# A change to a kernel

A Trainium2 kernel in raw Bass. Each change is traced through the code before it is run; then its result is given, and at the end why.

## The inputs

From the reference program:

~~~python
kernel_name = 'mk_gnn_resnorm_d4_gnn_r32_5e09a2'
~~~

The reference program's inputs, by name, type and shape:

~~~text
x: float32 [3125, 128]
src: int32 [50000]
dst: int32 [50000]
edge_attr_128: float32 [50000, 128]
L0_gnn_u: float32 [1, 64]
L0_gnn_W1a: float32 [256, 256]
L0_gnn_b1a: float32 [256]
L0_gnn_W1b: float32 [256, 256]
L0_gnn_b1b: float32 [256]
L0_gnn_W2a: float32 [384, 256]
L0_gnn_b2a: float32 [256]
L0_gnn_W2b: float32 [256, 128]
L0_gnn_b2b: float32 [128]
L1_gnn_W1: float32 [128, 128]
L1_gnn_att_src1: float32 [4, 32]
L1_gnn_att_dst1: float32 [4, 32]
L1_gnn_b1: float32 [128]
L1_gnn_W2: float32 [128, 128]
L1_gnn_att_src2: float32 [1, 128]
L1_gnn_att_dst2: float32 [1, 128]
L1_gnn_b2: float32 [128]
L2_gnn_Ws0: float32 [128, 256]
L2_gnn_Wn0: float32 [128, 256]
L2_gnn_b0: float32 [256]
L2_gnn_Ws1: float32 [256, 256]
L2_gnn_Wn1: float32 [256, 256]
L2_gnn_b1: float32 [256]
L2_gnn_Ws2: float32 [256, 128]
L2_gnn_Wn2: float32 [256, 128]
L2_gnn_b2: float32 [128]
L3_gnn_mlp_w: float32 [128, 128]
L3_gnn_mlp_b: float32 [128]
L3_gnn_scale: float32 [128]
~~~

## The kernel

This version passes the check below. Parts that the changes do not touch are left out, as marked.

~~~python
from contextlib import ExitStack
import concourse.bass as bass
from concourse import mybir
F32 = mybir.dt.float32
BF16 = mybir.dt.bfloat16
I32 = mybir.dt.int32
ALU = mybir.AluOpType
ACT = mybir.ActivationFunctionType
AX_X = mybir.AxisListType.X
P = 128
N_NODES, N_EDGES, D = 3125, 50000, 128
NB = -(-N_EDGES // P)
NT = 26
NODES = NT * P
S = NB + NT - 1
G = 4
PAIRS = 4
UNROLL = 4
NG = S // G
CH = 98
NCH = 4
BCH = S // 4
COLS = 416
NCOL = NODES // COLS
PAD_NODE = NODES - 1
RING_BLOCKS = 52
RING_GROUPS = RING_BLOCKS // G
NBG = -(-NB // G)
LAG = -(-(G - 1 + NT) // G)
NEG = -1.0e30
EPS = 1e-5
HEADS = 4
assert NG % (2 * PAIRS) == 0 and NG % UNROLL == 0 and UNROLL % 2 == 0 and S % (2 * G) == 0 and NCH * CH >= NB and NCOL * COLS == NODES and S <= 512 and NT * P > N_NODES + 1
assert RING_BLOCKS % G == 0 and RING_GROUPS > LAG + 1 and NB <= 8 * RING_BLOCKS
WEIGHTS = {"W1a": (2, 256), "W1bT": (2, 256), "W2a": (3, 256), "W2b": (2, 128), "gW1": (1, 128), "gW2": (1, 128),
           "gW1T": (1, 128), "gW2T": (1, 128), "att1": (1, 2), "att2": (1, 2), "b1b": (1, 2),
           "Ws0": (1, 256), "Wn0": (1, 256), "Ws1": (2, 256), "Wn1": (2, 256), "Ws2": (2, 128), "Wn2": (2, 128),
           "mlpT": (1, 128), "b2a": (1, 2), "sb0": (1, 2), "sb1": (1, 2)}
BIAS_ROWS = {"sb2": 128, "mlp_b": 128}
SPREAD_ROWS = {"b1a": 256, "b2b": 128, "gb1": 128, "gb2": 128, "scale": 128}
def offsets(sizes):
    at, out = 0, {}
# ... lines 43 to 46 left out
W_AT, W_COLS = offsets({k: c * n for k, (c, n) in WEIGHTS.items()})
B_AT, B_COLS = offsets(BIAS_ROWS)
R_AT, R_COLS = offsets(SPREAD_ROWS)
PASSES = ["mlp", "gat1", "gat2", "sage0", "sage1", "sage2", "pool"]
ROW = {"mlp": 256, "gat1": D + HEADS, "gat2": D + 1, "sage0": 128, "sage1": 256, "sage2": 128, "pool": 128}
SUMS = {"mlp": 2 * P + 1, "gat1": D + 2 * HEADS, "gat2": D + 2, "sage0": P, "sage1": 2 * P, "sage2": P, "pool": 2 * D}
SOFTMAX = {"gat1": (0, HEADS), "gat2": (1, 1), "pool": (2, 0)}
STAGES = [("tab0", 13, "dve"), ("Wc", 3, "dve"), ("att", 2, "dve"), ("mT", 14, "act"), ("flag", 7, "act"),
# ... lines 55 to 57 left out
FILLS = [(name, u, who) for name, n, who in STAGES for u in range(n)]
FIRST_FILL = {name: [f[0] for f in FILLS].index(name) for name, _, _ in STAGES}
RING = 4
TABLE_PARTS = 4
NPACK = -(-NT // 4)
TERMS = (384, 448)
def fills_read(upto, who):
    return sum(f[2] == who for f in FILLS[:upto])
def packs(per):
    return [list(range(a, min(a + per, NT))) for a in range(0, NT, per)]
SAGE = ["sage0", "sage1", "sage2"]
SQUARED = ["gat1", "gat2", "sage0", "sage1", "sage2", "pool"]
SUMMED_ON_DVE = ["mlp", "gat1", "gat2", "sage1", "pool"]
def ring_counts():
    out, had = {}, [0] * RING_GROUPS
    for k in SAGE:
        for j in range(NBG):
            had[j % RING_GROUPS] += 16 * min(G, NB - j * G)
            out[k, j] = had[j % RING_GROUPS]
    return out
RING_COUNT = ring_counts()
def program(nc, edges_i, src_blocks, ea_blocks, x_rows, xT_in, wpack, bpack, rpack, out):
    with ExitStack() as ctx:
        def sb(name, shape, dt=F32):
            return ctx.enter_context(nc.sbuf_tensor(name, shape, dt))
        def sem(name):
            return ctx.enter_context(nc.semaphore(name))
        table = {k: nc.dram_tensor(f"table_{k}", (NODES, ROW[k]), F32, kind="Internal").ap() for k in PASSES}
        neg_rows = nc.dram_tensor("neg_rows", (S, P), BF16, kind="Internal").ap()
        rel_rows = nc.dram_tensor("rel_rows", (S, P), BF16, kind="Internal").ap()
        ps = ctx.enter_context(nc.psum_tensor("ps", [P, 8, 512], F32))
# ... lines 89 to 91 left out
        h_sb = sb("h_sb", [P, NT, D + 2 * HEADS])
# ... lines 93 to 99 left out
        iota = sb("iota", [P, S])
# ... lines 101 to 103 left out
        dst_rel = sb("dst_rel", [P, S])
        last_rel = sb("last_rel", [P, S])
        tile_i = sb("tile_i", [1, S], I32)
        block_i = sb("block_i", [1, S], I32)
        slot_i = sb("slot_i", [1, S], I32)
        src_block = sb("src_block", [P, NB], I32)
        zeros = sb("zeros", [1, 512])
        adst = sb("adst", [P, NT, 3 * HEADS], BF16)
        Wc = sb("Wc", [P, 2, 256])
        bc = sb("bc", [1, 256])
        gcat = {"gat1": sb("gcat1", [P, D + 2 * HEADS]), "gat2": sb("gcat2", [P, D + 2])}
# ... lines 115 to 121 left out
        rows = sb("rows", [P, 2, G, 256])
        onehot = sb("onehot", [P, 2, G, P])
        ea_sb = sb("ea_sb", [P, 2, G, P])
        s_run = sb("s_run", [P, 2, G * P])
        w_run = sb("w_run", [P, 2, G * P])
        flat = big[:, :, :].rearrange("p a n -> p (a n)")
        def part_of_big(at, n):
            return flat[:, at:at + n]
        lo = 3 * NODES
        pre = part_of_big(lo, 2048).rearrange("p (b g f) -> p b g f", b=2, g=G)
        neg_part = part_of_big(lo + 2048, 2048).rearrange("p (b g f) -> p b g f", b=2, g=G)
        pos_part = part_of_big(lo + 4096, 2 * G * 257).rearrange("p (b g f) -> p b g f", b=2, g=G)
        rel_T = part_of_big(lo, 512).bitcast(BF16).rearrange("p (b n) -> p b n", b=2)
        logit = part_of_big(lo + 512, 1024).rearrange("p (b n) -> p b n", b=2)
        max_run = part_of_big(lo + 1536, 1028).rearrange("p (b n) -> p b n", b=2)
        gaps = part_of_big(lo + 2568, 2048).rearrange("p (b k n) -> p b k n", b=2, k=2)
        rise = part_of_big(lo + 4616, 1024).rearrange("p (b n) -> p b n", b=2)
        neg_b = part_of_big(lo + 5640, 512).bitcast(BF16).rearrange("p (b n) -> p b n", b=2)
        assert 5640 + 512 <= 2 * NODES and 4096 + 2 * G * 257 <= 2 * NODES
        rel_b = ea_sb[:, :, :, :].rearrange("p b g e -> p (b g e)")[:, 0:512].bitcast(BF16)\
            .rearrange("p (b n) -> p b n", b=2)
        edges_in = part_of_big(0, 2048).bitcast(I32)
# ... lines 144 to 158 left out
        def sum_rows(k):
            at = lo if k == "sage2" else 0
            return part_of_big(at, NT * SUMS[k]).rearrange("p (t f) -> p t f", t=NT)
        spare = big[:, 2, :]
        node_sums = ps[:, 0:7, :].rearrange("p a n -> p (a n)")[:, 0:NODES].rearrange("p (t f) -> p t f", t=NT)
        slot_f = s_run[0:1, 0, 0:S]
        over = s_run[0:1, 1, 0:S]
        big_rows = big[:, 3:5, :].rearrange("p a n -> p (a n)").rearrange("p (t f) -> p t f", t=NT)
        y_flat = y_sb[:, :, :].rearrange("p t f -> p (t f)")
        turned = y_flat[:, 0:2048].rearrange("p (b g f) -> p b g f", b=2, g=G)
# ... lines 169 to 171 left out
        def neg_node(m):
            return hidden[:, 0, m, :]
        def pos_node(m):
            return hidden[:, 1, m, :]
        def weight(name, c, m0=0, m=None):
            n = WEIGHTS[name][1]
            at = W_AT[name] + c * n + m0
            return w_sb[:, at:at + (n - m0 if m is None else m)]
# ... lines 180 to 186 left out
        def pick(t):
            return slice(t * P, (t + 1) * P)
# ... lines 189 to 199 left out
        sel_ready, cols_moved, rows_moved, tables_ready, rows_ready, rows_stored = (
            sem("sel_ready"), sem("cols_moved"), sem("rows_moved"), sem("tables_ready"), sem("rows_ready"),
            sem("rows_stored"))
        dve_link, act_link = sem("dve_link"), sem("act_link")
        fill_done, read_by = sem("fill_done"), {"act": sem("read_by_act"), "dve": sem("read_by_dve")}
        table_written = sem("table_written")
# ... lines 206 to 221 left out
        negative_ready, positive_ready = sem("negative_ready"), sem("positive_ready")
        agg_scaled = sem("agg_scaled")
        slots_ready, sums_read = sem("slots_ready"), sem("sums_read")
        ring_filled = [sem(f"ring_filled{q}") for q in range(RING_GROUPS)]
        src_loaded = sem("src_loaded")
        agg3_ready = sem("agg3_ready")
        out_written = sem("out_written")
        gathered = [sem("gathered0"), sem("gathered1")]
        idx_staged, pool_tick = sem("idx_staged"), sem("pool_tick")
        onehot_ready, summed, accumulated = sem("onehot_ready"), sem("summed"), sem("accumulated")
        ea_loaded = [sem("ea_loaded0"), sem("ea_loaded1")]
        edge_product, pre_ready, parts_ready, elu_ready = (
            sem("edge_product"), sem("pre_ready"), sem("parts_ready"), sem("elu_ready"))
# ... lines 235 to 243 left out
        def has(g, back=0):
            return not isinstance(g, int) or 0 <= g - back < NG
        def early(x, n):
            return isinstance(x, int) and x < n
        def slots(eng, slot, tail, head=2, tiles_of=None, ways=2):
            head = -(-head // UNROLL) * UNROLL
            def tiles(g, groups):
                if not tiles_of or not has(g, tiles_of[1]):
                    return [()] * groups
                values = step_values(tiles_of[0], tile_i, g - tiles_of[1], NT - 1, groups)
                return [(values[u * G:(u + 1) * G],) for u in range(groups)]
            for g in range(head):
                slot(g, g % ways, *tiles(g, 1)[0])
            with eng.Fori(head // UNROLL, NG // UNROLL) as i:
                values = tiles(i * UNROLL, UNROLL)
                for u in range(UNROLL):
                    slot(i * UNROLL + u, u % ways, *values[u])
            for g in range(NG, NG + tail):
                slot(g, g % ways, *tiles(g, 1)[0])
        def half(g, b):
            return g // 2 if isinstance(g, int) else (g - b) // 2
        def step_values(eng_type, ints, g, top, groups=1):
            return nc.values_load_multi_w_load_instructions(
                ints[0:1, bass.ds(g * G, groups * G)], engines=(eng_type,), min_val=0, max_val=top,
                skip_runtime_bounds_check_because="the merge path, counted on the chip, stays in the grid")[1]
        base = {k: NG * n for n, k in enumerate(PASSES)}
        def ring_of(k):
            at = {"sage0": 0, "sage1": 0, "sage2": 2 * NODES}[k]
            return part_of_big(at, RING_BLOCKS * ROW[k]).rearrange("p (r f) -> p r f", f=ROW[k])
        def loads_before(k):
            return sum(NG // 2 for p in PASSES[:PASSES.index(k)] if p not in SAGE)
        def sums_before(k):
            return G * NG * sum(p in SUMMED_ON_DVE for p in PASSES[:PASSES.index(k)])
        block = ctx.enter_context(nc.Block())
        @block.sync
        def _(sp):
            sp.dma_start(edges_in[0:CH, :], edges_i).then_inc(edges_loaded, 16)
            sp.dma_start(xT[:, :], xT_in).then_inc(x_loaded, 16)
            def write_parts(to, rows_sb, per, ready):
                units = packs(per)
# ... lines 284 to 296 left out
            def load_ea(g, b, freed, at):
                if not early(g, 2):
                    sp.wait_ge(freed, at + g - 1)
                for j, blk in enumerate(step_values(mybir.EngineType.SP, block_i, g, NB - 1)):
                    sp.dma_start(ea_sb[:, b, j, :], ea_blocks[bass.ds(blk, 1), :, :].rearrange("o p e -> p (o e)"))\
                      .then_inc(ea_loaded[b], 16)
# ... lines 303 to 307 left out
            low = big[:, 0:2, :].rearrange("p a n -> p (a n)").rearrange("p (t f) -> p t f", t=NT)
            write_table("mlp", wide, "tab0", 2, who="dve")
            sp.wait_ge(sel_ready, 1)
            slots(sp, lambda g, b: load_ea(g, b, edge_product, 0), 0)
            def softmax_rows(k):
                n, heads = SOFTMAX[k]
                sp.wait_ge(rows_stored, 128)
                sp.wait_ge(acc_zeroed, PASSES.index(k) + 1)
                def slot(s, b):
                    if has(s, 1):
                        if not early(s, 3):
                            sp.wait_ge(rise_ready, n * NG + s - 2)
                        load_rows_of(neg_rows, neg_b, neg_loaded, s - 1, 1 - b)
                    if has(s):
# ... lines 322 to 347 left out
        def _(pool):
# ... lines 349 to 351 left out
            def gather_pass(k, *freed):
                to, loaded = [rows[:, 0], rows[:, 1]], gathered
                n = len(to)
                staged = loads_before(k) // (NG // 2) * (NG // 2 + 1)
                def stage(pair, to):
                    pool.tensor_copy(idx_stage[:, to, :], src_idx[:, bass.ds(pair * 2 * G, 2 * G)])\
                        .then_inc(idx_staged, 1)
                def pair(p, par, peeled):
                    for b in range(2):
                        if not (peeled and p * 2 < n):
                            for read, read_at in freed:
                                pool.wait_ge(read, read_at + p * 2 + b - (n - 1))
                        if b == 0:
                            pool.wait_ge(idx_staged, staged + p + 1)
                            pool.sem_inc(pool_tick, 1)
                        else:
                            stage(p + 1, (par + 1) % PAIRS)
                        for j in range(G):
                            pool.indirect_dma_start(
                                to[(2 * par + b) % n][:, j, 0:ROW[k]], None, table[k],
                                bass.IndirectOffsetOnAxis(idx_stage[:, par, b * G + j:b * G + j + 1], 0))\
                                .then_inc(loaded[(2 * par + b) % n], 16)
                pool.wait_ge(table_written, 16 * TABLE_PARTS * (PASSES.index(k) + 1))
                if staged:
                    pool.wait_ge(idx_staged, staged)
                stage(0, 0)
                for p in range(PAIRS):
                    pair(p, p, True)
                with pool.Fori(1, NG // (2 * PAIRS)) as i:
                    for p in range(PAIRS):
                        pair(i * PAIRS + p, p, False)
            def gather_blocks(k):
                ring = ring_of(k)
                pool.wait_ge(table_written, 16 * TABLE_PARTS * (PASSES.index(k) + 1))
                for j in range(NBG):
                    if j >= RING_GROUPS:
                        pool.wait_ge(summed, base[k] + j - RING_GROUPS + LAG)
                    for block in range(j * G, min((j + 1) * G, NB)):
                        pool.indirect_dma_start(
                            ring[:, block % RING_BLOCKS, :], None, table[k],
                            bass.IndirectOffsetOnAxis(src_block[:, block:block + 1], 0))\
                            .then_inc(ring_filled[j % RING_GROUPS], 16)
            pool.wait_ge(src_loaded, 16)
            gather_pass("mlp", (pre_ready, 0))
            gather_pass("gat1", (leak_ready, 0), (taken, 0))
            gather_pass("gat2", (leak_ready, NG), (taken, NG))
            gather_blocks("sage0")
            gather_blocks("sage1")
            gather_blocks("sage2")
            gather_pass("pool", (taken, 2 * NG))
        @block.tensor
        def _(pe):
# ... lines 404 to 411 left out
            def fill(name, u):
                n = FIRST_FILL[name] + u
                if n >= RING:
                    who = FILLS[n - RING][2]
                    pe.wait_ge(read_by[who], fills_read(n - RING + 1, who))
                return ps[:, n % RING, :]
# ... lines 418 to 473 left out
                mm.then_inc(fill_done, 1)
            bank = fill("Wc", 2)
            for k in range(2):
                mm = pe.matmul(bank[0:1, 0:256], weight("b1b", 0, k, 1), weight("W2a", 1 + k),
                               start=(k == 0), stop=(k == 1))
            mm.then_inc(fill_done, 1)
            pe.wait_ge(att_built, 1)
            pe.matmul(fill("att", 0)[:, 0:2 * HEADS], weight("gW1T", 0), att_block[:, :], start=True, stop=True)\
              .then_inc(fill_done, 1)
            pe.matmul(fill("att", 1)[:, 0:2], weight("gW2T", 0), weight("att2", 0), start=True, stop=True)\
              .then_inc(fill_done, 1)
            def mlp_slot(g, b):
                if has(g):
                    if not early(g, 2):
                        pe.wait_ge(pre_ready, g - 1)
                    pe.wait_ge(ea_loaded[b], 16 * G * (half(g, b) + 1))
                    for j in range(G):
                        mm = pe.matmul(ps[:, 2 * b + j // 2, (j % 2) * 256:(j % 2) * 256 + 256], ea_sb[:, b, j, :],
                                       weight("W1a", 1), start=True, stop=True)
                    mm.then_inc(edge_product, 1)
                if has(g, 3):
                    pe.wait_ge(elu_ready, g - 2)
                    pe.wait_ge(onehot_ready, g - 2)
                    q = 1 - b
                    for j in range(G):
                        if has(g, 4):
                            pe.wait_ge(accumulated, G * (g - 4) + j + 1)
                        mm = pe.matmul(ps[:, 4 + j, 0:SUMS["mlp"]], onehot[:, q, j, :], pos_part[:, q, j, :],
                                       start=True, stop=True)
                    mm.then_inc(summed, 1)
            pe.wait_ge(read_by["dve"], fills_read(FIRST_FILL["mT"], "dve"))
            slots(pe, mlp_slot, 3, head=4)
            pe.wait_ge(mean_ready, 1)
            mean = sum_rows("mlp")
            for m in range(2):
# ... lines 509 to 628 left out
            row_products("h2", 3, D + 2, [(big[:, 3, :], gcat["gat2"][:, :])], None)
            pe.wait_ge(read_by["act"], fills_read(FIRST_FILL["x2T"], "act"))
            softmax_pass("gat2")
            turn_rows("x2T", lambda t: x_sb[:, t, :], x_ready, NPACK)
            def clear_sums():
                for bank in range(7):
                    n = min(512, NODES - bank * 512)
                    pe.matmul(ps[:, bank, 0:n], ones[0:1, :], zeros[0:1, 0:n], start=True, stop=False,
                              skip_group_check=True)
            def step_ints(ints, g, top):
                return nc.values_load_multi_w_load_instructions(
                    ints[0:1, g * G:(g + 1) * G], engines=(mybir.EngineType.PE,), min_val=0, max_val=top,
                    skip_runtime_bounds_check_because="the merge path, counted on the chip, stays in the grid")[1]
            def sum_pass(k):
                all_at = base[k]
                ring = ring_of(k)
                clear_sums()
                for g in range(NG):
                    b = g % 2
                    tiles = step_ints(tile_i, g, NT - 1)
                    slots_of = step_ints(slot_i, g, RING_BLOCKS - 1)
                    blocks = min(g, NBG - 1)
                    pe.wait_ge(ring_filled[blocks % RING_GROUPS], RING_COUNT[k, blocks])
                    pe.wait_ge(onehot_ready, all_at + g + 1)
                    def row(j, half):
                        return ring[:, bass.ds(slots_of[j], 1), half * P:(half + 1) * P].rearrange("p o f -> p (o f)")
                    for j in range(G):
                        to = node_sums[:, bass.ds(tiles[j], 1), :].rearrange("p o f -> p (o f)")
                        mm = pe.matmul(to, onehot[:, b, j, :], row(j, 0), start=False, stop=False, skip_group_check=True)
                    if k == "sage1":
                        if g:
                            pe.wait_ge(accumulated, sums_before(k) + G * g)
                        for j in range(G):
                            mm = pe.matmul(ps[:, 7, j * P:(j + 1) * P], onehot[:, b, j, :], row(j, 1), start=True, stop=True)
                    mm.then_inc(summed, 1)
            pe.wait_ge(slots_ready, 1)
            pe.wait_ge(read_by["act"], fills_read(FIRST_FILL["aT"], "act"))
            sum_pass("sage0")
            pe.wait_ge(sums_read, NPACK)
            turn_rows("aT", lambda t: y_sb[:, t, :], agg_scaled)
            pe.wait_ge(read_by["act"], fills_read(FIRST_FILL["sh0"], "act"))
            column_products("sh0", lambda m: [(weight("Ws0", 0, m * P, P), xT),
                                              (weight("Wn0", 0, m * P, P), sum_T[:, 0, :])])
            pe.wait_ge(read_by["act"], fills_read(FIRST_FILL["p1"], "act"))
            row_products("p1", 2, 256, [(big[:, 4, :], weight("Wn1", 0)), (big[:, 5, :], weight("Wn1", 1))], None)
            pe.wait_ge(read_by["act"], fills_read(FIRST_FILL["sh1"], "act"))
# ... lines 675 to 710 left out
        def _(act):
            links = [0]
            def link(ins):
                links[0] += 1
                ins.then_inc(act_link, 1)
                act.wait_ge(act_link, links[0])
# ... lines 717 to 722 left out
            def filled(name, u):
                n = FIRST_FILL[name] + u
                act.wait_ge(fill_done, n + 1)
                return ps[:, n % RING, :]
# ... lines 727 to 737 left out
            def square_distances(k, x, b, values):
                if not early(x, 2):
                    act.wait_ge(summed, base[k] + x - 1)
                for j in range(G):
                    ins = act.activation(onehot[:, b, j, :], iota[:, 0:P], ACT.Square,
                                         bias=values[:, bass.ds(x * G + j, 1)], scale=-1.0)
                ins.then_inc(squares_ready, 1)
            def mark_edges(nth, x, b):
                act.wait_ge(squares_ready, SQUARED.index(nth) * NG + x + 1)
                act.activation(onehot[:, b], onehot[:, b], ACT.Relu, bias=ones[:, 0:1], scale=-1.0)\
                   .then_inc(onehot_ready, 1)
# ... lines 749 to 753 left out
            mean = sum_rows("mlp")
            zeros = ones[:, 0:1].unsqueeze(2).to_broadcast([P, NT, SUMS["mlp"]])
            act.activation(mean, zeros, ACT.Copy, scale=0.0).then_inc(acc_zeroed, 1)
            def mlp_slot(g, b):
                act.wait_ge(pre_ready, g + 1)
                if not early(g, 2):
                    act.wait_ge(elu_ready, g - 1)
                act.activation(neg_part[:, b], pre[:, b], ACT.Relu, scale=-1.0).then_inc(parts_ready, 1)
                if not early(g, 2):
                    act.wait_ge(summed, g - 1)
                act.activation(pos_part[:, b, :, 0:256], pre[:, b], ACT.Relu).then_inc(parts_ready, 1)
                act.wait_ge(parts_ready, 3 * g + 2)
                act.activation(neg_part[:, b], neg_part[:, b], ACT.Exp, scale=-1.0).then_inc(parts_ready, 1)
            slots(act, mlp_slot, 0)
            for m in range(2):
                for u, tiles in enumerate(packs(4)):
                    act.activation(big[:, 3 + m, tiles[0] * P:(tiles[-1] + 1) * P],
# ... lines 771 to 888 left out
        def _(dve):
            links = [0]
            def link(ins):
                links[0] += 1
                ins.then_inc(dve_link, 1)
                dve.wait_ge(dve_link, links[0])
            dve.memset(zeros[:, :], 0.0)
            link(dve.memset(ones[:, :], 1.0))
            dve.wait_ge(iotas_ready, 2)
            dve.tensor_copy(iota[:, :], iota_i[:, :])
            link(dve.tensor_copy(part[:, :], part_i[:, :]))
# ... lines 900 to 916 left out
            for c in range(NCH):
                ins = dve.tensor_scalar(sel[0:CH, c, :], block_f[0:CH, :], chunk_part[0:CH, c:c + 1], None, ALU.is_equal)
            ins.then_inc(sel_ready, 1)
            link(dve.memset(src_idx[:, :], 0))
            def filled(name, u):
                n = FIRST_FILL[name] + u
                dve.wait_ge(fill_done, n + 1)
                return ps[:, n % RING, :]
# ... lines 925 to 958 left out
                dve.tensor_copy(Wc[:, m, :], filled("Wc", m)[:, 0:256]).then_inc(read_by["dve"], 1)
            dve.tensor_copy(bc[:, :], filled("Wc", 2)[0:1, 0:256]).then_inc(read_by["dve"], 1)
            dve.tensor_copy(gcat["gat1"][:, D:D + 2 * HEADS], filled("att", 0)[:, 0:2 * HEADS])\
               .then_inc(read_by["dve"], 1)
            dve.tensor_copy(gcat["gat2"][:, D:D + 2], filled("att", 1)[:, 0:2]).then_inc(read_by["dve"], 1)
            dve.tensor_copy(gcat["gat1"][:, 0:D], weight("gW1", 0))
            link(dve.tensor_copy(gcat["gat2"][:, 0:D], weight("gW2", 0)))
            def zero(k, what):
                dve.memset(what, 0.0).then_inc(acc_zeroed, 1)
                dve.wait_ge(acc_zeroed, PASSES.index(k) + 1)
            def make_onehot(k, g, b, values):
                dve.tensor_tensor(onehot[:, b], iota[:, 0:P].unsqueeze(1).to_broadcast([P, G, P]),
                                  values[:, bass.ds(g * G, G)].unsqueeze(2).to_broadcast([P, G, P]),
                                  ALU.is_equal).then_inc(onehot_ready, 1)
            def adding(k, g, tiles, bank_of, acc):
                def add(j):
                    to = acc(tiles[j])
                    done = sums_before(k) + G * g + j
                    if not (isinstance(done, int) and done == 0):
                        dve.wait_ge(accumulated, done)
                    dve.tensor_tensor(to, to, bank_of(j), ALU.add).then_inc(accumulated, 1)
                return add
            def accumulate(k, g, tiles, bank_of, acc):
                add = adding(k, g, tiles, bank_of, acc)
                for j in range(G):
                    add(j)
            dve.wait_ge(rows_stored, 128)
            mean = sum_rows("mlp")
            dve.wait_ge(table_written, 16 * TABLE_PARTS)
            link(dve.memset(pos_part[:, :, :, 256:257], 1.0))
            def mlp_slot(g, b, tiles=None):
                if isinstance(g, int) and g == 3:
                    dve.wait_ge(acc_zeroed, 1)
                if has(g, 3):
                    dve.wait_ge(summed, g - 2)
                    add = adding("mlp", g - 3, tiles, lambda j: ps[:, 4 + j, 0:SUMS["mlp"]].unsqueeze(1),
                                 lambda t: mean[:, bass.ds(t, 1), :])
                for j in range(G):
                    if has(g, 3):
                        add(j)
                    if has(g):
                        if j == 0:
                            dve.wait_ge(edge_product, g + 1)
                            dve.wait_ge(gathered[b], 16 * G * (half(g, b) + 1))
                            if not early(g, 2):
                                dve.wait_ge(parts_ready, 3 * (g - 1))
                        ins = dve.tensor_tensor(pre[:, b, j, :], ps[:, 2 * b + j // 2, (j % 2) * 256:(j % 2) * 256 + 256],
                                                rows[:, b, j, :], ALU.add)
                if has(g):
                    ins.then_inc(pre_ready, 1)
                if has(g, 1):
                    q = 1 - b
                    if not early(g, 3):
                        dve.wait_ge(summed, g - 2)
                    make_onehot("mlp", g - 1, q, dst_rel)
                    dve.wait_ge(parts_ready, 3 * g)
                    dve.scalar_tensor_tensor(pos_part[:, q, :, 0:256], neg_part[:, q], -1.0,
                                             pos_part[:, q, :, 0:256], ALU.add, ALU.add)\
                       .then_inc(elu_ready, 1)
            slots(dve, mlp_slot, 3, head=4, tiles_of=(mybir.EngineType.DVE, 3))
            dve.wait_ge(accumulated, G * NG)
            link(dve.tensor_scalar(inv_row[:, :].unsqueeze(2), mean[:, :, 2 * P:2 * P + 1], 1.0, None, ALU.max))
            link(dve.reciprocal(inv_row[:, :], inv_row[:, :]))
            link(dve.tensor_tensor(mean, mean, inv_row[:, :].unsqueeze(2).to_broadcast([P, NT, SUMS["mlp"]]),
                                   ALU.mult))
# ... lines 1024 to 1040 left out
            def of_pack(u):
                return slice(packs(4)[u][0], packs(4)[u][-1] + 1)
# ... lines 1043 to 1166 left out
                    def add(j):
                        pass
# ... lines 1169 to 1256 left out
            in_packs(*attention_output("gat1", softmax_pass("gat1"), "gb1"), pause, pause, positive_side, join_elu)
            dve.wait_ge(read_by["act"], fills_read(FIRST_FILL["x2T"], "act"))
            split_terms("gat2")
            def join_attention(u):
                dve.wait_ge(attended, NPACK + u + 1)
                dve.tensor_tensor(y_sb[:, of_pack(u), :], y_sb[:, of_pack(u), :], x_sb[:, of_pack(u), :], ALU.add)\
                   .then_inc(y_made, 1)
            norm(2, *attention_output("gat2", softmax_pass("gat2"), "gb2"), join_attention)
            link(dve.tensor_copy(slot_f, block_i[:, :]))
            for n in (4, 2, 1):
                link(dve.tensor_scalar(over, slot_f, float(n * RING_BLOCKS), float(-n * RING_BLOCKS), ALU.is_ge, ALU.mult))
                link(dve.tensor_tensor(slot_f, slot_f, over, ALU.add))
            dve.tensor_copy(slot_i[:, :], slot_f).then_inc(slots_ready, 1)
            def sum_pass(k):
                if k == "sage1":
                    for g in range(NG):
                        add_wide(g)
                    dve.wait_ge(accumulated, sums_before(k) + G * NG)
                dve.wait_ge(summed, base[k] + NG)
            def add_wide(g):
                tiles = step_values(mybir.EngineType.DVE, tile_i, g, NT - 1)
                dve.wait_ge(summed, base["sage1"] + g + 1)
                accumulate("sage1", g, tiles, lambda j: ps[:, 7, j * P:(j + 1) * P].unsqueeze(1),
                           lambda t: y_sb[:, bass.ds(t, 1), :])
# ... lines 1281 to 1381 left out
def kernel(**inputs):
# ... lines 1383 to 1387 left out
    for name, a in lay_out(inputs).items():
        arrays[f"in_{name}"] = a
        args.append(nc.dram_tensor(f"in_{name}", a.shape, _mybir.dt.from_np(a.dtype), kind="ExternalInput").ap())
    args.append(nc.dram_tensor("out_0", (N_NODES, D), F32, kind="ExternalOutput").ap())
# ... lines 1392 to 1395 left out
~~~

## The check

Each version is built for the chip and then run in the instruction-level simulator with its race detector on. The run must end, and the outputs must be finite and agree with the reference within bounds. A version can fail by a data race, a semaphore race, a deadlock, NaN or inf, wrong values, a read of memory that it has not written, or a refusal by the build. The simulator fills memory that was never written with NaN and refuses most reads of bytes that still belong to an earlier tile.

## Change 1, to the kernel above

~~~diff
--- before.py
+++ after.py
@@ -23,15 +23,15 @@
 COLS = 416
 NCOL = NODES // COLS
 PAD_NODE = NODES - 1
-RING_BLOCKS = 52
-RING_GROUPS = RING_BLOCKS // G
+RING_GROUPS = {"mlp": 12, "sage0": 13, "sage1": 13, "sage2": 13}
+RING_FIRST = {"mlp": 9, "sage0": 0, "sage1": 0, "sage2": 0}
 NBG = -(-NB // G)
 LAG = -(-(G - 1 + NT) // G)
 NEG = -1.0e30
 EPS = 1e-5
 HEADS = 4
 assert NG % (2 * PAIRS) == 0 and NG % UNROLL == 0 and UNROLL % 2 == 0 and S % (2 * G) == 0 and NCH * CH >= NB and NCOL * COLS == NODES and S <= 512 and NT * P > N_NODES + 1
-assert RING_BLOCKS % G == 0 and RING_GROUPS > LAG + 1 and NB <= 8 * RING_BLOCKS
+assert all(n > LAG + 1 and NB + RING_FIRST[k] <= 16 * n * G for k, n in RING_GROUPS.items())
 WEIGHTS = {"W1a": (2, 256), "W1bT": (2, 256), "W2a": (3, 256), "W2b": (2, 128), "gW1": (1, 128), "gW2": (1, 128),
            "gW1T": (1, 128), "gW2T": (1, 128), "att1": (1, 2), "att2": (1, 2), "b1b": (1, 2),
            "Ws0": (1, 256), "Wn0": (1, 256), "Ws1": (2, 256), "Wn1": (2, 256), "Ws2": (2, 128), "Wn2": (2, 128),
@@ -66,14 +66,14 @@
 def packs(per):
     return [list(range(a, min(a + per, NT))) for a in range(0, NT, per)]
 SAGE = ["sage0", "sage1", "sage2"]
-SQUARED = ["gat1", "gat2", "sage0", "sage1", "sage2", "pool"]
+SQUARED = ["mlp", "gat1", "gat2", "sage0", "sage1", "sage2", "pool"]
 SUMMED_ON_DVE = ["mlp", "gat1", "gat2", "sage1", "pool"]
 def ring_counts():
-    out, had = {}, [0] * RING_GROUPS
-    for k in SAGE:
+    out, had = {}, [0] * max(RING_GROUPS.values())
+    for k, n in RING_GROUPS.items():
         for j in range(NBG):
-            had[j % RING_GROUPS] += 16 * min(G, NB - j * G)
-            out[k, j] = had[j % RING_GROUPS]
+            had[j % n] += 16 * min(G, NB - j * G)
+            out[k, j] = had[j % n]
     return out
 RING_COUNT = ring_counts()
 def program(nc, edges_i, src_blocks, ea_blocks, x_rows, xT_in, wpack, bpack, rpack, out):
@@ -105,7 +105,8 @@
         last_rel = sb("last_rel", [P, S])
         tile_i = sb("tile_i", [1, S], I32)
         block_i = sb("block_i", [1, S], I32)
-        slot_i = sb("slot_i", [1, S], I32)
+        slot_i = {"mlp": sb("slot_mlp", [1, S], I32), "sage": sb("slot_sage", [1, S], I32)}
+        neg_one = sb("neg_one", [P, 1])
         src_block = sb("src_block", [P, NB], I32)
         zeros = sb("zeros", [1, 512])
         adst = sb("adst", [P, NT, 3 * HEADS], BF16)
@@ -128,16 +129,17 @@
         def part_of_big(at, n):
             return flat[:, at:at + n]
         lo = 3 * NODES
-        pre = part_of_big(lo, 2048).rearrange("p (b g f) -> p b g f", b=2, g=G)
-        neg_part = part_of_big(lo + 2048, 2048).rearrange("p (b g f) -> p b g f", b=2, g=G)
-        pos_part = part_of_big(lo + 4096, 2 * G * 257).rearrange("p (b g f) -> p b g f", b=2, g=G)
+        MLP_RING = lo - RING_FIRST["mlp"] * ROW["mlp"]
+        halves = [run[:, :, :].rearrange("p b n -> p (b n)").rearrange("p (g f) -> p g f", g=G) for run in (s_run, w_run)]
+        elus = h_sb[:, :, :].rearrange("p t f -> p (t f)")[:, 0:2 * G * 257].rearrange("p (b g f) -> p b g f", b=2, g=G)
         rel_T = part_of_big(lo, 512).bitcast(BF16).rearrange("p (b n) -> p b n", b=2)
         logit = part_of_big(lo + 512, 1024).rearrange("p (b n) -> p b n", b=2)
         max_run = part_of_big(lo + 1536, 1028).rearrange("p (b n) -> p b n", b=2)
         gaps = part_of_big(lo + 2568, 2048).rearrange("p (b k n) -> p b k n", b=2, k=2)
         rise = part_of_big(lo + 4616, 1024).rearrange("p (b n) -> p b n", b=2)
         neg_b = part_of_big(lo + 5640, 512).bitcast(BF16).rearrange("p (b n) -> p b n", b=2)
-        assert 5640 + 512 <= 2 * NODES and 4096 + 2 * G * 257 <= 2 * NODES
+        assert 5640 + 512 <= 2 * NODES and 2 * G * 257 <= NT * (D + 2 * HEADS)
+        assert NT * SUMS["mlp"] <= MLP_RING and MLP_RING + RING_GROUPS["mlp"] * G * ROW["mlp"] <= 6 * NODES
         rel_b = ea_sb[:, :, :, :].rearrange("p b g e -> p (b g e)")[:, 0:512].bitcast(BF16)\
             .rearrange("p (b n) -> p b n", b=2)
         edges_in = part_of_big(0, 2048).bitcast(I32)
@@ -161,8 +163,8 @@
             return part_of_big(at, NT * SUMS[k]).rearrange("p (t f) -> p t f", t=NT)
         spare = big[:, 2, :]
         node_sums = ps[:, 0:7, :].rearrange("p a n -> p (a n)")[:, 0:NODES].rearrange("p (t f) -> p t f", t=NT)
-        slot_f = s_run[0:1, 0, 0:S]
-        over = s_run[0:1, 1, 0:S]
+        slot_f = {"mlp": ea_sb[0:1, 0, :, :].rearrange("p g e -> p (g e)")[:, 0:S], "sage": s_run[0:1, 0, 0:S]}
+        over = {"mlp": ea_sb[0:1, 1, :, :].rearrange("p g e -> p (g e)")[:, 0:S], "sage": s_run[0:1, 1, 0:S]}
         big_rows = big[:, 3:5, :].rearrange("p a n -> p (a n)").rearrange("p (t f) -> p t f", t=NT)
         y_flat = y_sb[:, :, :].rearrange("p t f -> p (t f)")
         turned = y_flat[:, 0:2048].rearrange("p (b g f) -> p b g f", b=2, g=G)
@@ -222,7 +224,7 @@
         negative_ready, positive_ready = sem("negative_ready"), sem("positive_ready")
         agg_scaled = sem("agg_scaled")
         slots_ready, sums_read = sem("slots_ready"), sem("sums_read")
-        ring_filled = [sem(f"ring_filled{q}") for q in range(RING_GROUPS)]
+        ring_filled = [sem(f"ring_filled{q}") for q in range(max(RING_GROUPS.values()))]
         src_loaded = sem("src_loaded")
         agg3_ready = sem("agg3_ready")
         out_written = sem("out_written")
@@ -266,12 +268,18 @@
             return nc.values_load_multi_w_load_instructions(
                 ints[0:1, bass.ds(g * G, groups * G)], engines=(eng_type,), min_val=0, max_val=top,
                 skip_runtime_bounds_check_because="the merge path, counted on the chip, stays in the grid")[1]
+        def step_ints(eng_type, ints, g, top):
+            return nc.values_load_multi_w_load_instructions(
+                ints[0:1, g * G:(g + 1) * G], engines=(eng_type,), min_val=0, max_val=top,
+                skip_runtime_bounds_check_because="the merge path, counted on the chip, stays in the grid")[1]
+        def pre(b):
+            return ps[:, 2 * b:2 * b + 2, :].rearrange("p a n -> p (a n)").rearrange("p (g f) -> p g f", g=G)
         base = {k: NG * n for n, k in enumerate(PASSES)}
         def ring_of(k):
-            at = {"sage0": 0, "sage1": 0, "sage2": 2 * NODES}[k]
-            return part_of_big(at, RING_BLOCKS * ROW[k]).rearrange("p (r f) -> p r f", f=ROW[k])
+            at = {"mlp": MLP_RING, "sage0": 0, "sage1": 0, "sage2": 2 * NODES}[k]
+            return part_of_big(at, RING_GROUPS[k] * G * ROW[k]).rearrange("p (r f) -> p r f", f=ROW[k])
         def loads_before(k):
-            return sum(NG // 2 for p in PASSES[:PASSES.index(k)] if p not in SAGE)
+            return sum(NG // 2 for p in PASSES[:PASSES.index(k)] if p not in RING_GROUPS)
         def sums_before(k):
             return G * NG * sum(p in SUMMED_ON_DVE for p in PASSES[:PASSES.index(k)])
         block = ctx.enter_context(nc.Block())
@@ -308,6 +316,7 @@
             low = big[:, 0:2, :].rearrange("p a n -> p (a n)").rearrange("p (t f) -> p t f", t=NT)
             write_table("mlp", wide, "tab0", 2, who="dve")
             sp.wait_ge(sel_ready, 1)
+            sp.wait_ge(slots_ready, 1)
             slots(sp, lambda g, b: load_ea(g, b, edge_product, 0), 0)
             def softmax_rows(k):
                 n, heads = SOFTMAX[k]
@@ -380,24 +389,26 @@
                 with pool.Fori(1, NG // (2 * PAIRS)) as i:
                     for p in range(PAIRS):
                         pair(i * PAIRS + p, p, False)
-            def gather_blocks(k):
-                ring = ring_of(k)
+            def gather_blocks(k, freed, at, lag):
+                ring, n = ring_of(k), RING_GROUPS[k]
                 pool.wait_ge(table_written, 16 * TABLE_PARTS * (PASSES.index(k) + 1))
                 for j in range(NBG):
-                    if j >= RING_GROUPS:
-                        pool.wait_ge(summed, base[k] + j - RING_GROUPS + LAG)
+                    if j >= n:
+                        pool.wait_ge(freed, at + j - n + lag)
                     for block in range(j * G, min((j + 1) * G, NB)):
+                        if k == "mlp" and block == n * G - RING_FIRST[k]:
+                            pool.wait_ge(slots_ready, 1)
                         pool.indirect_dma_start(
-                            ring[:, block % RING_BLOCKS, :], None, table[k],
+                            ring[:, (block + RING_FIRST[k]) % (n * G), :], None, table[k],
                             bass.IndirectOffsetOnAxis(src_block[:, block:block + 1], 0))\
-                            .then_inc(ring_filled[j % RING_GROUPS], 16)
+                            .then_inc(ring_filled[j % n], 16)
             pool.wait_ge(src_loaded, 16)
-            gather_pass("mlp", (pre_ready, 0))
+            gather_blocks("mlp", pre_ready, 0, LAG)
             gather_pass("gat1", (leak_ready, 0), (taken, 0))
             gather_pass("gat2", (leak_ready, NG), (taken, NG))
-            gather_blocks("sage0")
-            gather_blocks("sage1")
-            gather_blocks("sage2")
+            gather_blocks("sage0", summed, base["sage0"], LAG)
+            gather_blocks("sage1", summed, base["sage1"], LAG)
+            gather_blocks("sage2", summed, base["sage2"], LAG)
             gather_pass("pool", (taken, 2 * NG))
         @block.tensor
         def _(pe):
@@ -474,35 +485,38 @@
                 mm.then_inc(fill_done, 1)
             bank = fill("Wc", 2)
             for k in range(2):
-                mm = pe.matmul(bank[0:1, 0:256], weight("b1b", 0, k, 1), weight("W2a", 1 + k),
-                               start=(k == 0), stop=(k == 1))
+                pe.matmul(bank[0:1, 0:256], weight("b1b", 0, k, 1), weight("W2a", 1 + k), start=(k == 0), stop=False)
+            pe.wait_ge(read_by["dve"], fills_read(FIRST_FILL["Wc"] + 2, "dve"))
+            for m in range(2):
+                mm = pe.matmul(bank[0:1, 0:256], neg_one[:, :], Wc[:, m, :], start=False, stop=(m == 1))
             mm.then_inc(fill_done, 1)
             pe.wait_ge(att_built, 1)
             pe.matmul(fill("att", 0)[:, 0:2 * HEADS], weight("gW1T", 0), att_block[:, :], start=True, stop=True)\
               .then_inc(fill_done, 1)
             pe.matmul(fill("att", 1)[:, 0:2], weight("gW2T", 0), weight("att2", 0), start=True, stop=True)\
               .then_inc(fill_done, 1)
-            def mlp_slot(g, b):
-                if has(g):
-                    if not early(g, 2):
-                        pe.wait_ge(pre_ready, g - 1)
-                    pe.wait_ge(ea_loaded[b], 16 * G * (half(g, b) + 1))
-                    for j in range(G):
-                        mm = pe.matmul(ps[:, 2 * b + j // 2, (j % 2) * 256:(j % 2) * 256 + 256], ea_sb[:, b, j, :],
-                                       weight("W1a", 1), start=True, stop=True)
-                    mm.then_inc(edge_product, 1)
-                if has(g, 3):
-                    pe.wait_ge(elu_ready, g - 2)
-                    pe.wait_ge(onehot_ready, g - 2)
-                    q = 1 - b
-                    for j in range(G):
-                        if has(g, 4):
-                            pe.wait_ge(accumulated, G * (g - 4) + j + 1)
-                        mm = pe.matmul(ps[:, 4 + j, 0:SUMS["mlp"]], onehot[:, q, j, :], pos_part[:, q, j, :],
-                                       start=True, stop=True)
-                    mm.then_inc(summed, 1)
+            def edge_products(g):
+                if g >= 2:
+                    pe.wait_ge(elu_ready, g - 1)
+                pe.wait_ge(ea_loaded[g % 2], 16 * G * (g // 2 + 1))
+                for j in range(G):
+                    mm = pe.matmul(pre(g % 2)[:, j, :], ea_sb[:, g % 2, j, :], weight("W1a", 1), start=True, stop=True)
+                mm.then_inc(edge_product, 1)
+            def sum_hidden(g):
+                pe.wait_ge(elu_ready, g + 1)
+                pe.wait_ge(onehot_ready, g + 1)
+                for j in range(G):
+                    if g:
+                        pe.wait_ge(accumulated, G * (g - 1) + j + 1)
+                    mm = pe.matmul(ps[:, 4 + j, 0:SUMS["mlp"]], onehot[:, g % 2, j, :], elus[:, g % 2, j, :],
+                                   start=True, stop=True)
+                mm.then_inc(summed, 1)
             pe.wait_ge(read_by["dve"], fills_read(FIRST_FILL["mT"], "dve"))
-            slots(pe, mlp_slot, 3, head=4)
+            for g in range(NG + 2):
+                if g < NG:
+                    edge_products(g)
+                if g >= 2:
+                    sum_hidden(g - 2)
             pe.wait_ge(mean_ready, 1)
             mean = sum_rows("mlp")
             for m in range(2):
@@ -635,20 +649,16 @@
                     n = min(512, NODES - bank * 512)
                     pe.matmul(ps[:, bank, 0:n], ones[0:1, :], zeros[0:1, 0:n], start=True, stop=False,
                               skip_group_check=True)
-            def step_ints(ints, g, top):
-                return nc.values_load_multi_w_load_instructions(
-                    ints[0:1, g * G:(g + 1) * G], engines=(mybir.EngineType.PE,), min_val=0, max_val=top,
-                    skip_runtime_bounds_check_because="the merge path, counted on the chip, stays in the grid")[1]
             def sum_pass(k):
                 all_at = base[k]
                 ring = ring_of(k)
                 clear_sums()
                 for g in range(NG):
                     b = g % 2
-                    tiles = step_ints(tile_i, g, NT - 1)
-                    slots_of = step_ints(slot_i, g, RING_BLOCKS - 1)
+                    tiles = step_ints(mybir.EngineType.PE, tile_i, g, NT - 1)
+                    slots_of = step_ints(mybir.EngineType.PE, slot_i["sage"], g, RING_GROUPS[k] * G - 1)
                     blocks = min(g, NBG - 1)
-                    pe.wait_ge(ring_filled[blocks % RING_GROUPS], RING_COUNT[k, blocks])
+                    pe.wait_ge(ring_filled[blocks % RING_GROUPS[k]], RING_COUNT[k, blocks])
                     pe.wait_ge(onehot_ready, all_at + g + 1)
                     def row(j, half):
                         return ring[:, bass.ds(slots_of[j], 1), half * P:(half + 1) * P].rearrange("p o f -> p (o f)")
@@ -661,7 +671,7 @@
                         for j in range(G):
                             mm = pe.matmul(ps[:, 7, j * P:(j + 1) * P], onehot[:, b, j, :], row(j, 1), start=True, stop=True)
                     mm.then_inc(summed, 1)
-            pe.wait_ge(slots_ready, 1)
+            pe.wait_ge(slots_ready, 2)
             pe.wait_ge(read_by["act"], fills_read(FIRST_FILL["aT"], "act"))
             sum_pass("sage0")
             pe.wait_ge(sums_read, NPACK)
@@ -754,17 +764,18 @@
             mean = sum_rows("mlp")
             zeros = ones[:, 0:1].unsqueeze(2).to_broadcast([P, NT, SUMS["mlp"]])
             act.activation(mean, zeros, ACT.Copy, scale=0.0).then_inc(acc_zeroed, 1)
-            def mlp_slot(g, b):
+            def exponentials_of_hidden(g):
                 act.wait_ge(pre_ready, g + 1)
-                if not early(g, 2):
+                if g >= 2:
                     act.wait_ge(elu_ready, g - 1)
-                act.activation(neg_part[:, b], pre[:, b], ACT.Relu, scale=-1.0).then_inc(parts_ready, 1)
-                if not early(g, 2):
-                    act.wait_ge(summed, g - 1)
-                act.activation(pos_part[:, b, :, 0:256], pre[:, b], ACT.Relu).then_inc(parts_ready, 1)
-                act.wait_ge(parts_ready, 3 * g + 2)
-                act.activation(neg_part[:, b], neg_part[:, b], ACT.Exp, scale=-1.0).then_inc(parts_ready, 1)
-            slots(act, mlp_slot, 0)
+                act.activation(halves[g % 2], pre(g % 2), ACT.Relu, scale=-1.0).then_inc(parts_ready, 1)
+                act.wait_ge(parts_ready, 2 * g + 1)
+                act.activation(halves[g % 2], halves[g % 2], ACT.Exp, scale=-1.0).then_inc(parts_ready, 1)
+            act.wait_ge(tables_ready, 1)
+            for g in range(NG):
+                square_distances("mlp", g, g % 2, dst_rel)
+                mark_edges("mlp", g, g % 2)
+                exponentials_of_hidden(g)
             for m in range(2):
                 for u, tiles in enumerate(packs(4)):
                     act.activation(big[:, 3 + m, tiles[0] * P:(tiles[-1] + 1) * P],
@@ -893,6 +904,7 @@
                 ins.then_inc(dve_link, 1)
                 dve.wait_ge(dve_link, links[0])
             dve.memset(zeros[:, :], 0.0)
+            dve.memset(neg_one[:, :], -1.0)
             link(dve.memset(ones[:, :], 1.0))
             dve.wait_ge(iotas_ready, 2)
             dve.tensor_copy(iota[:, :], iota_i[:, :])
@@ -918,6 +930,15 @@
                 ins = dve.tensor_scalar(sel[0:CH, c, :], block_f[0:CH, :], chunk_part[0:CH, c:c + 1], None, ALU.is_equal)
             ins.then_inc(sel_ready, 1)
             link(dve.memset(src_idx[:, :], 0))
+            def find_slots(k):
+                n = RING_GROUPS[{"mlp": "mlp", "sage": "sage0"}[k]] * G
+                link(dve.tensor_copy(slot_f[k], block_i[:, :]))
+                if k == "mlp":
+                    link(dve.tensor_scalar(slot_f[k], slot_f[k], float(RING_FIRST[k]), None, ALU.add))
+                for m in (8, 4, 2, 1):
+                    link(dve.tensor_scalar(over[k], slot_f[k], float(m * n), float(-m * n), ALU.is_ge, ALU.mult))
+                    link(dve.tensor_tensor(slot_f[k], slot_f[k], over[k], ALU.add))
+                dve.tensor_copy(slot_i[k][:, :], slot_f[k]).then_inc(slots_ready, 1)
             def filled(name, u):
                 n = FIRST_FILL[name] + u
                 dve.wait_ge(fill_done, n + 1)
@@ -966,10 +987,6 @@
             def zero(k, what):
                 dve.memset(what, 0.0).then_inc(acc_zeroed, 1)
                 dve.wait_ge(acc_zeroed, PASSES.index(k) + 1)
-            def make_onehot(k, g, b, values):
-                dve.tensor_tensor(onehot[:, b], iota[:, 0:P].unsqueeze(1).to_broadcast([P, G, P]),
-                                  values[:, bass.ds(g * G, G)].unsqueeze(2).to_broadcast([P, G, P]),
-                                  ALU.is_equal).then_inc(onehot_ready, 1)
             def adding(k, g, tiles, bank_of, acc):
                 def add(j):
                     to = acc(tiles[j])
@@ -984,38 +1001,37 @@
                     add(j)
             dve.wait_ge(rows_stored, 128)
             mean = sum_rows("mlp")
-            dve.wait_ge(table_written, 16 * TABLE_PARTS)
-            link(dve.memset(pos_part[:, :, :, 256:257], 1.0))
-            def mlp_slot(g, b, tiles=None):
-                if isinstance(g, int) and g == 3:
+            link(dve.memset(elus[:, :, :, 256:257], 1.0))
+            find_slots("mlp")
+            def add_node_terms(g):
+                slots_of = step_ints(mybir.EngineType.DVE, slot_i["mlp"], g, RING_GROUPS["mlp"] * G - 1)
+                blocks = min(g, NBG - 1)
+                dve.wait_ge(edge_product, g + 1)
+                dve.wait_ge(ring_filled[blocks % RING_GROUPS["mlp"]], RING_COUNT["mlp", blocks])
+                for j in range(G):
+                    ins = dve.tensor_tensor(pre(g % 2)[:, j:j + 1, :], pre(g % 2)[:, j:j + 1, :],
+                                            ring_of("mlp")[:, bass.ds(slots_of[j], 1), :], ALU.add)
+                ins.then_inc(pre_ready, 1)
+            def join_hidden(g):
+                dve.wait_ge(parts_ready, 2 * (g + 1))
+                if g >= 2:
+                    dve.wait_ge(summed, g - 1)
+                dve.scalar_tensor_tensor(elus[:, g % 2, :, 0:256], pre(g % 2), 0.0, halves[g % 2], ALU.max, ALU.add)\
+                   .then_inc(elu_ready, 1)
+            def add_sums(g):
+                tiles = step_ints(mybir.EngineType.DVE, tile_i, g, NT - 1)
+                if g == 0:
                     dve.wait_ge(acc_zeroed, 1)
-                if has(g, 3):
-                    dve.wait_ge(summed, g - 2)
-                    add = adding("mlp", g - 3, tiles, lambda j: ps[:, 4 + j, 0:SUMS["mlp"]].unsqueeze(1),
-                                 lambda t: mean[:, bass.ds(t, 1), :])
-                for j in range(G):
-                    if has(g, 3):
-                        add(j)
-                    if has(g):
-                        if j == 0:
-                            dve.wait_ge(edge_product, g + 1)
-                            dve.wait_ge(gathered[b], 16 * G * (half(g, b) + 1))
-                            if not early(g, 2):
-                                dve.wait_ge(parts_ready, 3 * (g - 1))
-                        ins = dve.tensor_tensor(pre[:, b, j, :], ps[:, 2 * b + j // 2, (j % 2) * 256:(j % 2) * 256 + 256],
-                                                rows[:, b, j, :], ALU.add)
-                if has(g):
-                    ins.then_inc(pre_ready, 1)
-                if has(g, 1):
-                    q = 1 - b
-                    if not early(g, 3):
-                        dve.wait_ge(summed, g - 2)
-                    make_onehot("mlp", g - 1, q, dst_rel)
-                    dve.wait_ge(parts_ready, 3 * g)
-                    dve.scalar_tensor_tensor(pos_part[:, q, :, 0:256], neg_part[:, q], -1.0,
-                                             pos_part[:, q, :, 0:256], ALU.add, ALU.add)\
-                       .then_inc(elu_ready, 1)
-            slots(dve, mlp_slot, 3, head=4, tiles_of=(mybir.EngineType.DVE, 3))
+                dve.wait_ge(summed, g + 1)
+                accumulate("mlp", g, tiles, lambda j: ps[:, 4 + j, 0:SUMS["mlp"]].unsqueeze(1),
+                           lambda t: mean[:, bass.ds(t, 1), :])
+            for g in range(NG + 2):
+                if g < NG:
+                    add_node_terms(g)
+                if 1 <= g <= NG:
+                    join_hidden(g - 1)
+                if g >= 2:
+                    add_sums(g - 2)
             dve.wait_ge(accumulated, G * NG)
             link(dve.tensor_scalar(inv_row[:, :].unsqueeze(2), mean[:, :, 2 * P:2 * P + 1], 1.0, None, ALU.max))
             link(dve.reciprocal(inv_row[:, :], inv_row[:, :]))
@@ -1262,11 +1278,7 @@
                 dve.tensor_tensor(y_sb[:, of_pack(u), :], y_sb[:, of_pack(u), :], x_sb[:, of_pack(u), :], ALU.add)\
                    .then_inc(y_made, 1)
             norm(2, *attention_output("gat2", softmax_pass("gat2"), "gb2"), join_attention)
-            link(dve.tensor_copy(slot_f, block_i[:, :]))
-            for n in (4, 2, 1):
-                link(dve.tensor_scalar(over, slot_f, float(n * RING_BLOCKS), float(-n * RING_BLOCKS), ALU.is_ge, ALU.mult))
-                link(dve.tensor_tensor(slot_f, slot_f, over, ALU.add))
-            dve.tensor_copy(slot_i[:, :], slot_f).then_inc(slots_ready, 1)
+            find_slots("sage")
             def sum_pass(k):
                 if k == "sage1":
                     for g in range(NG):
~~~

### Trace

1. The diff, hunk by hunk.
- Constants: `RING_GROUPS` becomes a dict (mlp 12, sage 13), with `RING_FIRST` mlp 9 and a new assert.
- `SQUARED` gains "mlp" in front, and `ring_counts` counts mlp first.
- `slot_i` becomes two tensors, and `neg_one` is new.
- `pre` moves to PSUM banks 0-3, `neg_part` becomes `halves` in `s_run`/`w_run`, and `pos_part` becomes `elus` in `h_sb`. The mlp ring is placed in `big`.
- `slot_f`/`over` for mlp are put in `ea_sb`, and `ring_filled` is sized 13.
- `step_ints` is shared, `pre(b)` is added, and `ring_of` and `loads_before` change.
- SP waits on `slots_ready` before `load_ea`.
- Pool: `gather_blocks` serves mlp.
- PE: the `Wc` bias fill gains `neg_one` matmuls, the mlp loop is unrolled, and the sage wait becomes `slots_ready` 2.
- ACT: makes the mlp one-hots and exponentials.
- DVE: `neg_one` memset, `find_slots`, a new mlp loop, and `find_slots("sage")`.

2. Constants. NB=391, NBG=98, S=416, NG=104, LAG=ceil(29/4)=8, NODES=3328, lo=9984. `MLP_RING`=9984-2304=7680. The mean needs 26*257=6682, below 7680. The ring ends at 7680+12*4*256=19968=6*3328. `elus` needs 2056 of 3536 columns. Both asserts hold, and 391+9=400 is below 768.

3. Ring slots. Does an offset of 9 split a group differently on its next turn? Group 0 has slots 9-12; group 12 has blocks 48-51, (48+9)%48=9, so slots 9-12 again. Block 39 takes slot 0 at column 7680, and there `pool.wait_ge(slots_ready, 1)` stands. That increment follows `dve.wait_ge(rows_stored, 128)`. Who else held the columns from lo upward before `table_written` is only partly printed.

4. Ring reuse. The last slot that can use group j is 4j+3+25=4j+28, in step j+7, so `pre_ready` must be j+8. Group j+12 waits for `at + j + 8`, which matches. Step g needs group min(g,97); group g is issued after `pre_ready` g-4, so there is no cycle.

5. `ring_filled`. Can group j+12's increments meet the wait for group j? Group j+12 is issued after `pre_ready` j+8, and DVE met group j's wait at step j. Group 97 adds 48, and `ring_counts` uses min(G, 391-388)=3. Sage counts begin on top of mlp's in the same dict order. The counts agree.

6. `find_slots` arithmetic. The largest value is 390+9=399. Subtracting 8*48=384 leaves 15. 383 gives 383-192=191, -96=95, -48=47. For sage n=52, and 416 is never reached. Every intermediate op is wrapped in `link`. Scratch in `ea_sb` is safe from the loads because SP waits for `slots_ready` first.

7. Bias fill. ELU plus one is max(x,0)+exp(min(x,0)); subtracting the column sums of Wc restores it. The PE waits for `fills_read(FIRST_FILL["Wc"] + 2)`=15 DVE reads, so both Wc copies have completed, and `neg_one`, an earlier DVE memset, is covered too. Group flags are start on k=0 only and stop on the last. Nodes without edges depend on how the flag multiplies bc, which is left out.

8. PE loop. At g=2, `edge_products(2)` waits for `elu_ready` 1; DVE trip 1 runs `join_hidden(0)`. `sum_hidden(0)` needs elu 1 and one-hot 1. DVE trip 2 needs `edge_product` 3, issued before `sum_hidden(0)`, then `summed` 1. At g=3, `sum_hidden(1)` waits for accumulated 1 to 4, supplied by `add_sums(0)`. The last trips 104 and 105 only sum and add. No cycle appears.

9. PSUM. `pre(0)` is banks 0-1, `pre(1)` banks 2-3, sums banks 4-7. DVE writes `pre`, ACT reads after `pre_ready` g+1, and DVE reads again after `parts_ready` 2(g+1). PE rewrites after `elu_ready` g-1. Each pair of engines is separated. DVE has one PSUM input in both new operations, which the Trainium skill's PSUM page allows.

10. ACT. `square_distances` waits for `summed` x-1, protecting `onehot`. `mark_edges("mlp")` waits for `squares_ready` x+1, and later passes shift by NG through `SQUARED.index`. `onehot_ready` still totals 104 in mlp. `halves` is rewritten only after `elu_ready` g-1. What `tables_ready` 1 covers is left out.

11. The new reader of `slot_i["mlp"]`. Who orders it with its writer? The writer is the last line of `find_slots`: `dve.tensor_copy(slot_i[k][:, :], slot_f[k]).then_inc(slots_ready, 1)`, with no `link`. The next DVE code is `add_node_terms(0)`, whose first line is `slots_of = step_ints(mybir.EngineType.DVE, slot_i["mlp"], g, ...)`, loading elements 0-3 into registers. The definitions of functions between them issue nothing.

12. Does some wait close it indirectly? SP loads `ea_sb` only after `slots_ready` 1, PE's edge product needs that load, and DVE waits for `edge_product` 1. That wait stands after the register load in `add_node_terms`, so it protects the tensor operations and the later loads but not trip 0's. SP and Pool wait on `slots_ready`; DVE never does.

13. Does the queue order suffice? The Trainium skill's PSUM page separates engine instructions from sequencer work, the sequencer waiting only for earlier instructions to be dispatched. Its VectorE page says the drain does not make a same-engine read after write safe. The copy of 416 elements may therefore be in flight while the register load reads its row. The load would see unwritten bytes and could choose a wrong ring slot. In the old code the first reader of `slot_i` was PE, behind `pe.wait_ge(slots_ready, 1)`.

14. Remaining: `loads_before` now omits mlp, so gat1 has staged=0 and starts its gathers at count zero; `gathered` is no longer raised in mlp. PE waits for `slots_ready` 2 before sage, after both increments. Both agree.

15. Weighing. The rings, counts, banks and loop order close. The open access is trip 0's DVE load from `slot_i["mlp"]` right after the unawaited copy, present on every schedule. The forecast is a data race reported there, with a read of unwritten memory as the less likely label. The remaining doubt is whether the register-load helper itself orders the access.

Verdict before the run: it fails with a data race (chance of passing: 30 in 100).

### Result

The version read memory that it had not written, or went out of bounds.

~~~text
RuntimeError: Attempt to read data for sbuf tensor slot_mlp (id: 25) accessed memory that's uninitialized
~~~

## Trying a fix

Step 11 found this fault: `slot_mlp` is the tensor behind `slot_i["mlp"]`, which trip 0's `step_ints` loads before the `find_slots` copy has landed. A repair can make DVE itself wait for that copy's `slots_ready` increment, once, ahead of the first load.

~~~diff
--- before.py
+++ after.py
@@ -1004,4 +1004,5 @@
             link(dve.memset(elus[:, :, :, 256:257], 1.0))
             find_slots("mlp")
+            dve.wait_ge(slots_ready, 1)
             def add_node_terms(g):
                 slots_of = step_ints(mybir.EngineType.DVE, slot_i["mlp"], g, RING_GROUPS["mlp"] * G - 1)
~~~

The wait stands between the copy and every DVE load of `slot_i["mlp"]`, so all 416 elements are written first. Only DVE raises `slots_ready`, and the copy is already issued, so no deadlock arises. The second increment is ordered after this wait, so the counts stay sound. The remaining risk is a fault hidden behind the first, such as an earlier user of the ring's columns or the removed `table_written` wait, in left-out lines. Chance of passing: 77 in 100.

The patched version passed the check.

The run confirms that the wait ends the uninitialized read and that nothing left-out fails this check; the patched version was not run on a chip. The patch cures the fault. It keeps the whole change. The same wait could stand in `add_node_terms`, before the load, for `g == 0`.

## Why change 1 failed

The rule that decides the case comes from the Trainium skill. Its PSUM page says the sequencer waits only for earlier instructions to be dispatched, and its VectorE page says the drain does not make a same-engine read after write safe. A wait on the writer's increment, or on one that is ordered after it, or an explicit drain of that engine is therefore needed before the load. Before the change, the printed reader was PE, behind `pe.wait_ge(slots_ready, 1)`. By those pages a chip could be harmed too: stale integers could pick the wrong ring rows, or rows outside the ring (not run).

The trace in hindsight. Steps 11 to 13 reached the cause; step 15 chose the wrong label. It called the fault a data race and ranked "a read of unwritten memory as the less likely label", although step 13 had already said "The load would see unwritten bytes". What went unchecked is which checker the early read meets. The printed code has one writer of `slot_i["mlp"]`, and trip 0's load is its first read. A read ahead of that only write meets memory never written, and the check says the simulator fills such memory with NaN and lists its read among the failures. A race label would have fitted better had the tensor held earlier contents.

The doubt in step 15, that the load helper might order the access, had evidence against it in the passing code: PE's own `step_ints` loads of `slot_i` stood behind an explicit `pe.wait_ge(slots_ready, 1)`, though that case crosses engines. The patched version passed with the same kind of wait on DVE.

Step 8 has a harmless slip: trip 104 does not "only sum and add", since on DVE it also runs `join_hidden(103)`.

To carry over. When a change makes the engine that writes an index table also load registers from it, look for a wait on the table's last write before the first load. If that write is the table's only one and the load runs ahead of it, forecast a read of unwritten memory rather than a race.
